# A change to a kernel

A Trainium2 kernel in raw Bass. Each change is traced through the code before it is run; then its result is given, and at the end why.

## The inputs

The reference program's inputs, by name, type and shape:

~~~text
x: float32 [64, 64, 512]
itok_B_0_7: int32 [64]
itok_B_0_6: int32 [64]
L0_cond_weights: float32 [8, 64, 64]
L0_ffn_w_gate_up: float32 [4096, 512]
L0_ffn_w_proj: float32 [512, 2048]
L1_cond_W: float32 [512, 512]
L1_cond_A: float32 [8, 16, 512]
L1_cond_Bm: float32 [8, 512, 16]
L1_cond_scalings: float32 [8]
L1_ffn_router_w: float32 [4096, 512]
L1_ffn_router_b: float32 [4096]
L1_ffn_expert_w: float32 [8, 512, 512]
L1_ffn_expert_b: float32 [8, 512]
~~~

## The kernel

This version passes the check below. Parts that the changes do not touch are left out, as marked.

~~~python
from contextlib import ExitStack
import concourse.bass as bass
from concourse import mybir
F32 = mybir.dt.float32
F32R = mybir.dt.float32r
BF16 = mybir.dt.bfloat16
I32 = mybir.dt.int32
U16 = mybir.dt.uint16
ALU = mybir.AluOpType
ACT = mybir.ActivationFunctionType
AX = mybir.AxisListType
P = 128
D = 512
DC = D // P
NB_SAMPLES = 64
C = 64
T = NB_SAMPLES * C
BLK = 512
SUB = BLK // P
NBLK = T // BLK
SPB = BLK // C
HID = 4 * D
HC = HID // P
GROUP = 64
E = 8
RANK = 16
NT = T // P
PT = 8
KT = 12
KD = 2
EPS = 1.1920928955078125e-07
SCALE_FLOOR = 1.0011717677116394e-08
UW = 2 * D
STEP = [128.0, 32.0, 8.0, 2.0]
UNITS = [u for j in range(HC) for u in ([("up", j), ("down", j // 2)] if j % 2 == 0 else [("up", j)])]
NU = len(UNITS)
def units_of(j):
    return [k for k, u in enumerate(UNITS) if u == ("up", j) or (j % 2 == 0 and u == ("down", j // 2))]
FRONT_AT = {1: ("t0",), 2: ("t1",), 3: ("xa",), 5: ("h0",), 7: ("h1",)}
RING = 6
AHEAD = 2
GU_ORDER = []
FIRST = ["q0", "q1", "mix0@0", "mix1@0", "q2"]
PAIRS = HC // 2
def quant_of(h):
    return [3 * h + 3, 3 * h + 4, 3 * h + 5] if h < PAIRS - 1 else []
for _h in range(PAIRS):
    _j = 2 * _h
    FIRST.append(f"gu{_j}@0")
    GU_ORDER.append((0, _j))
    if _h:
        FIRST.append(f"gu{_j - 2}@1")
        GU_ORDER.append((1, _j - 2))
    FIRST += [f"q{k}" for k in quant_of(_h)[:2]]
    FIRST.append(f"gu{_j + 1}@0")
    GU_ORDER.append((0, _j + 1))
    if _h:
        FIRST.append(f"gu{_j - 1}@1")
        GU_ORDER.append((1, _j - 1))
    else:
        FIRST += ["mix0@1", "mix1@1"]
    FIRST += [f"q{k}" for k in quant_of(_h)[2:]]
SECOND = ["ss"] + [f"gu{_j}" for _j in range(HC - AHEAD, HC)] + ["t0", "t1", "xa", "h0", "h1"]
GU_ORDER += [(1, _j) for _j in range(HC - AHEAD, HC)]
REST = ["mix0", "mix1", "ss"]
# ... lines 66 to 68 left out
TAIL = ["ss", "t0", "t1", "xa", "h0", "h1"]
KEPT = list(range(HC - RING, HC - 1))
SECOND_ORDER = KEPT + list(range(HC - RING)) + [HC - 1]
def second_slot(p):
    if p == HC - 1:
        return (HC - 1) % RING
    return KEPT[p % len(KEPT)] % RING
def use(i, name):
    if isinstance(i, int):
        if i < 2 and f"{name}@{i}" in FIRST:
            n = FIRST.index(f"{name}@{i}")
        elif i == 0:
            n = FIRST.index(name)
        elif i == 1:
            n = len(FIRST) + SECOND.index(name)
        elif i == NBLK:
            n = len(FIRST) + len(SECOND) + (NBLK - 2) * len(REST) + TAIL.index(name)
        else:
            n = len(FIRST) + len(SECOND) + (i - 2) * len(REST) + REST.index(name)
        return n, n
    base = len(FIRST) + len(SECOND) - 2 * len(REST) + REST.index(name)
    return i * len(REST) + base, base
def gu_count(i, j):
    return GU_ORDER.index((i, j)) if isinstance(i, int) and i < 2 else i * HC + j
def first_block(i):
    return isinstance(i, int) and i == 0
assert len(REST) % 2 == 0 and len(FIRST) % 2 == 0 and len(SECOND) % 2 == 0
def build(nc, x, idx7, idx6, cond_w, w_ffn, WcT, AT, Bt, scal, rwT, rb, ewT, eb, out):
    h_dram = nc.dram_tensor("h_scratch", (NT, P, DC, 2, P), F32, kind="Internal").ap()
    lead_dram = nc.dram_tensor("lead_scratch", (NT, P, D), F32, kind="Internal").ap()
    code_dram = nc.dram_tensor("code_scratch", (NT, P, 4 * D), BF16, kind="Internal").ap()
    hid_dram = nc.dram_tensor("hid_scratch", (HC - RING, P, BLK), F32, kind="Internal").ap()
    x1_dram = nc.dram_tensor("x1_scratch", (T, D), F32, kind="Internal").ap()
    root = ExitStack()
    with root:
        def sb(name, shape, dt, ctx=root):
            return ctx.enter_context(nc.sbuf_tensor(name, shape, dt))
        def pb(name, shape, ctx=root, dt=F32):
            return ctx.enter_context(nc.psum_tensor(name, shape, dt))
        def sem(name):
            return root.enter_context(nc.semaphore(name))
        ident = sb("ident", [P, P], F32)
        pa = ExitStack()
        wgu = sb("wgu", [P, DC, 2 * HID], F32R, pa)
        wpj = sb("wpj", [P, HC, D], F32R, pa)
        y_hi = sb("y_hi", [P, DC, BLK], F32R, pa)
        y_lo = sb("y_lo", [P, DC, BLK], F32R, pa)
        x_mix = sb("x_mix", [P, SUB, D], F32, pa)
        gate = sb("gate", [P, 2, BLK], F32, pa)
        hid = sb("hid", [P, 2, BLK], F32, pa)
        hid_hi = sb("hid_hi", [P, 2, BLK], F32R, pa)
        hid_lo = sb("hid_lo", [P, 2, BLK], F32R, pa)
        mixw = sb("mixw", [P, SUB, P], F32, pa)
        mixw1 = sb("mixw1", [P, SUB, P], F32, pa)
        hid1 = sb("hid1", [P, RING, BLK], F32, pa)
        group_mean = sb("group_mean", [P, P], BF16, pa)
        py = ExitStack()
        y1_hi = sb("y1_hi", [P, DC, BLK], F32R, py)
        y1_lo = sb("y1_lo", [P, DC, BLK], F32R, py)
        py.close()
        wc_hi = sb("wc_hi", [P, DC, D], F32R, pa)
        wc_lo = sb("wc_lo", [P, DC, D], F32R, pa)
        a_hi = sb("a_hi", [P, DC, P], F32R, pa)
        a_lo = sb("a_lo", [P, DC, P], F32R, pa)
        b_hi = sb("b_hi", [P, D], F32R, pa)
        b_lo = sb("b_lo", [P, D], F32R, pa)
        x_res = sb("x_res", [P, SUB, D], F32, pa)
        sq = sb("sq", [P, BLK], F32, pa)
        sumsq = sb("sumsq", [P, BLK], F32, pa)
        ones_col = sb("ones_col", [P, 1], F32, pa)
        var = sb("var", [P, SUB], F32, pa)
        inv = sb("inv", [P, SUB], F32, pa)
        minus_half = sb("minus_half", [P, SUB], F32, pa)
        subject_i = sb("subject_i", [1, NB_SAMPLES], I32, pa)
        idx_i = sb("idx_i", [P, NB_SAMPLES], I32, pa)
# ... lines 144 to 160 left out
        ht = sb("ht", [P, 2, 2, BLK], F32R, pa)
        slot = [pb(f"slot{s}", [P, 2, BLK], pa) for s in range(2)]
        pj = [pb(f"pj{s}", [P, D], pa) for s in range(SUB)]
        pa.close()
        pbc = ExitStack()
# ... lines 166 to 172 left out
        HO = D // 2
        bias_sb = sb("bias_sb", [P, 2, E, HO], F32, p2)
# ... lines 175 to 187 left out
        L = sb("L", [P, 2, E, HO], F32, p2)
# ... lines 189 to 212 left out
        dconst = sem("dconst")
# ... lines 214 to 222 left out
        mixw1_in = sem("mixw1_in")
        hid1_out = [sem(f"hid1_out{s}") for s in range(RING)]
        hid1_in = [sem(f"hid1_in{s}") for s in range(RING)]
        qraw_in = [sem(f"qraw_in{b}") for b in range(3)]
        filled = sem("filled")
        drained = sem("drained")
        act_half = sem("act_half")
        gate_ready = sem("gate_ready")
# ... lines 231 to 248 left out
        braw_in = sem("braw_in")
# ... lines 250 to 275 left out
        exp_step = sem("exp_step")
        out_done = [sem("out_done0"), sem("out_done1")]
        block = root.enter_context(nc.Block())
        A_USES = len(FIRST) + len(SECOND) + (NBLK - 2) * len(REST) + len(TAIL)
        def l1_use(l, name):
            return use(l + 1, name)
        def act_halves(i, k):
            if isinstance(i, int) and i == 0:
                return k
            return 2 + (i - 1) * 6 + k
        def l1_halves(l, k):
            if isinstance(l, int) and l == NBLK - 1:
                return 2 + (NBLK - 1) * 6 + k
            return act_halves(l + 1, 2 + k)
        XB = x.rearrange("(i s p) t -> i p s t", s=SUB, p=P)
        X1B = x1_dram.rearrange("(i s p) t -> i p s t", s=SUB, p=P)
        HB = h_dram.rearrange("(i s) p c v k -> i c v p s k", s=SUB)
        HT = h_dram.rearrange("n p c v k -> n p (c v k)")
        OT = out.rearrange("(n p) d -> n p d", p=P)
        X1T = x1_dram.rearrange("(n p) d -> n p d", p=P)
        EWT = ewT.rearrange("(c p) (e o) -> e p c o", p=P, o=D)
        def one(ap, i):
            if isinstance(i, int):
                return ap[i]
            names = " ".join("abcdef"[:len(ap.shape) - 1])
            return ap[bass.ds(i, 1)].rearrange(f"z {names} -> (z a) {names[2:]}"
                                               .replace("(z a)", "(z a)"))
        @block.sync
        def _(sp):
            def gather_mix(i, w, done):
                for q in range(SPB):
                    v = sp.value_load(subject_i[0:1, bass.ds(i * SPB + q, 1)], min_val=0, max_val=E - 1)
                    r = (q % 2) * C
                    sp.dma_start(w[r:r + C, q // 2, r:r + C],
                                 cond_w[bass.ds(v * C, C), :]).then_inc(done, 16)
            def load_h(n, u):
                sp.dma_start(hb[:, u, :, :, :].bitcast(F32).rearrange("p c v k -> p (c v k)"), one(HT, n)).then_inc(hb_in[u], 16)
            def keep_hid(j):
                sp.wait_ge(drained, use(1, f"gu{j}")[0] + 1)
                sp.dma_start(hid_dram[j], hid1[:, j % RING, :]).then_inc(hid1_out[j % RING], 16)
            def fetch_hid(r):
                p = len(KEPT) + r
                sp.wait_ge(hid1_out[r % RING], 16 * (r // RING + 1))
                sp.wait_ge(lo_ready, HC + r + 1)
                sp.wait_ge(sq_ready, HC + r + 1)
                sp.dma_start(hid1[:, second_slot(p), :], hid_dram[r]).then_inc(hid1_in[second_slot(p)], 16)
            sp.dma_start(subject_i[:, :], idx7).then_inc(subject_in, 16)
            sp.wait_ge(dconst, 2)
            sp.wait_ge(subject_in, 16)
            gather_mix(0, mixw, mixw_in)
            def load_raw(k):
                sp.wait_ge(q_in, 2 * (k - 2))
                sp.dma_start(q_raw[:, k % 3, :], w_ffn[k]).then_inc(qraw_in[k % 3], 16)
            load_raw(3)
            load_raw(4)
            sp.dma_start(x_res[:, :, :], one(XB, 1)).then_inc(xmix1_in, 16)
            gather_mix(1, mixw1, mixw1_in)
            sp.dma_start(hid1[:, RING - 2, :].rearrange("p (c n) -> p c n", c=DC),
                         AT.rearrange("(c p) n -> p c n", p=P)).then_inc(raw_small, 16)
            sp.dma_start(hid1[:, RING - 1, :], Bt).then_inc(raw_small, 16)
            sp.dma_start(idx_i[:, :], idx6).then_inc(small_in, 16)
            sp.dma_start(scal_sb[:, :], scal).then_inc(small_in, 16)
            for k in range(5, NU):
                load_raw(k)
                if k == 9:
                    sp.wait_ge(drained, use(1, "mix1")[0] + 1)
                    sp.dma_start(x_mix[:, :, :], WcT.rearrange("(c p) n -> p c n", p=P)).then_inc(raw_small, 16)
                    sp.dma_start(x_res[:, :, :], one(XB, 0)).then_inc(xres_in, 16)
                for j in range(HC - RING):
                    if k == units_of(j + RING)[0]:
                        keep_hid(j)
            for r in range(3):
                fetch_hid(r)
            sp.wait_ge(w_lo_ready, 3)
            sp.dma_start(x_mix[:, :, :], one(XB, 2)).then_inc(xmix_in, 16)
            gather_mix(2, mixw, mixw_in)
            for r in range(3, HC - RING):
                fetch_hid(r)
            with sp.Fori(3, NBLK) as i:
                mixed = sp.snap(use(i - 1, "mix1")[0] + 1)
                sp.wait_ge(drained, mixed)
                sp.dma_start(x_mix[:, :, :], one(XB, i)).then_inc(xmix_in, 16)
                gather_mix(i, mixw, mixw_in)
            sp.wait_ge(drained, use(NBLK - 1, "mix1")[0] + 1)
            sp.dma_start(bias_sb[:, :, :, :], rb).then_inc(braw_in, 16)
            sp.wait_ge(drained, use(NBLK - 1, f"gu{HC - 1}")[0] + 1)
            for e in range(E):
                sp.dma_start(rraw[:, e, :, :].rearrange("p c o -> p (c o)"), rwT[e]).then_inc(rraw_in[e], 16)
# ... lines 364 to 368 left out
            def spill_lead(n, u):
                sp.dma_start(one(lead_dram, n), lead[:, u, :]).then_inc(lead_out[u], 16)
            def spill_half(n, s):
                sp.dma_start(one(code_dram, n)[:, s * (2 * D):(s + 1) * (2 * D)],
                             half_code[:, s, :, :].bitcast(BF16).rearrange("p q n -> p (q n)")).then_inc(half_out[s], 16)
            def load_lead(n, u):
                sp.dma_start(lead_in[:, u, :], one(lead_dram, n)).then_inc(spill_in[u], 16)
            def load_halves(n):
                sp.dma_start(half_in[:, :, :, :].bitcast(BF16).rearrange("p s q n -> p (s q n)"), one(code_dram, n)).then_inc(half_in_done, 16)
            def spill(n, u, first, both, second):
                sp.wait_ge(joined, first)
                spill_half(n, 0)
                sp.wait_ge(lead_ready, both)
                spill_lead(n, u)
                sp.wait_ge(joined, second)
                spill_half(n, 1)
# ... lines 385 to 394 left out
            def tiles(m):
                left = [sp.snap(m * (2 * PT) + (u + 1) * PT) for u in range(2)]
                marks = [[sp.snap(m * 4 + (2 * u + k)) for k in (1, 2, 2)] for u in range(2)]
                for u in range(2):
                    sp.wait_ge(plane_filled, left[u])
                    load_h(m * 2 + (2 + u), u)
                    spill(m * 2 + u, u, *marks[u])
# ... lines 402 to 424 left out
            def ahead(n, u, wait):
                if isinstance(n, int) and n == 0:
                    sp.wait_ge(bias_step, 1)
                else:
                    sp.wait_ge(exp_step, wait)
                sp.dma_start(xin[:, u, :], one(X1T, n + 2)).then_inc(x1_in[u], 16)
            def ahead_choices(n, u, wait, ready):
                sp.wait_ge(decoded, ready)
                load_halves(n + 3)
                sp.wait_ge(summed, wait)
                load_lead(n + 3, 1 - u)
# ... lines 436 to 454 left out
        def _(pool):
            nc.gpsimd.iota(adapter_i[:, :], pattern=[[0, 1]], base=0, channel_multiplier=1).then_inc(consts, 1)
            nc.gpsimd.memset(ident[:, :], 0.0).then_inc(ident_ready, 1)
            pool.wait_ge(ident_ready, 1)
            nc.gpsimd.affine_select(out=ident[:, :], in_=ident[:, :], compare_op=ALU.not_equal, fill=1.0,
                                    base=0, pattern=[[-1, P]], channel_multiplier=1).then_inc(ident_ready, 1)
            nc.gpsimd.memset(minus_half[:, :], -0.5).then_inc(ident_ready, 1)
            pool.wait_ge(ident_ready, 3)
            def power(i):
                pool.wait_ge(drained, use(i + 1, "ss")[0] + 1)
                if not (isinstance(i, int) and i == 0):
                    pool.wait_ge(x1_ready, i * SUB)
                nc.gpsimd.tensor_tensor(inv[:, :], var[:, :], minus_half[:, :], ALU.pow).then_inc(inv_ready, 1)
            power(0)
            with pool.Fori(1, NBLK - 1) as i:
                power(i)
            power(NBLK - 1)
        @block.scalar
        def _(act):
            def small_weights():
                act.wait_ge(raw_small, 32)
                nc.scalar.activation(a_hi[:, :, :], hid1[:, RING - 2, :].rearrange("p (c n) -> p c n", c=DC), ACT.Copy).then_inc(w_hi_ready, 1)
                nc.scalar.activation(b_hi[:, :], hid1[:, RING - 1, :], ACT.Copy).then_inc(w_hi_ready, 1)
            def linear_weights():
                act.wait_ge(raw_small, 48)
                act.wait_ge(filled, use(1, f"gu{HC - 1}")[0] + 1)
                nc.scalar.activation(wc_hi[:, :, :], x_mix[:, :, :], ACT.Copy).then_inc(w_hi_ready, 1)
            def mix(i):
                y = y1_hi if isinstance(i, int) and i == 1 else y_hi
                for u in range(2):
                    n, s = use(i, f"mix{u}")
                    act.wait_ge(filled, n + 1)
                    nc.scalar.activation(y[:, 2 * u:2 * u + 2, :], slot[s % 2][:, :, :], ACT.Copy)\
                        .then_inc(act_half, 1)
            def quant_in(k):
                act.wait_ge(qraw_in[k % 3], 16 * (k // 3 + 1))
                if k >= 3:
                    act.wait_ge(q_done, k - 2)
                nc.scalar.activation(q_mag[:, k % 3, :], q_raw[:, k % 3, :], ACT.Abs).then_inc(q_in, 1)
                nc.scalar.activation(q_sign[:, k % 3, :], q_raw[:, k % 3, :], ACT.Sign).then_inc(q_in, 1)
            def quant_out(k):
                act.wait_ge(q_done, k + 1)
                what, j = UNITS[k]
                if what == "up":
                    nc.scalar.activation(wgu[:, :, 2 * j * P:(2 * j + 2) * P],
                                         q_res[:, k % 2, :].rearrange("p (c k) -> p c k", c=DC), ACT.Copy).then_inc(w_done, 1)
                else:
                    nc.scalar.activation(wpj[:, 2 * j:2 * j + 2, :],
                                         q_res[:, k % 2, :].rearrange("p (c k) -> p c k", c=2), ACT.Copy).then_inc(w_done, 1)
            def silu(i, j):
                n, s = use(i, f"gu{j}")
                act.wait_ge(filled, n + 1)
                if isinstance(i, int) and i < 2:
                    k = gu_count(i, j)
                    if k >= 2:
                        act.wait_ge(drained, use(GU_ORDER[k - 2][0], f"gu{GU_ORDER[k - 2][1]}")[0] + 1)
                else:
                    k = j
                    act.wait_ge(drained, (use(i, f"gu{j - 2}")[0] if j >= 2 else use(i, "mix0")[0]) + 1)
                nc.scalar.activation(gate[:, k % 2, :], slot[s % 2][:, 0, :], ACT.Silu).then_inc(gate_ready, 1)
            def high(i, j, h):
                if not (first_block(i) and j < 2):
                    act.wait_ge(proj_done, i * HC + (j - 1))
                nc.scalar.activation(hid_hi[:, j % 2, :], h, ACT.Copy).then_inc(hi_ready, 1)
            def square(i, j, h):
                if not (first_block(i) and j == 0):
                    act.wait_ge(ss_ready, i * HC + j)
                nc.scalar.activation(sq[:, :], h, ACT.Square).then_inc(sq_ready, 1)
            def high_and_square(i, j, h):
                high(i, j, h)
                square(i, j, h)
            hid_square = square
            def hidden(i, j, square=True):
                act.wait_ge(drained, use(i, f"gu{j}")[0] + 1)
                high(i, j, hid[:, j % 2, :])
                if square:
                    hid_square(i, j, hid[:, j % 2, :])
            def second_hidden(p):
                j = SECOND_ORDER[p]
                if j in KEPT or j == HC - 1:
                    act.wait_ge(drained, use(1, f"gu{j}")[0] + 1)
                else:
                    act.wait_ge(hid1_in[second_slot(p)], 16 * (j // len(KEPT) + 1))
                high_and_square(1, p, hid1[:, second_slot(p), :])
            def turn(l, u):
                n, s = l1_use(l, f"t{u}")
                act.wait_ge(filled, n + 1)
                nc.scalar.activation(x1t_hi[:, 2 * u:2 * u + 2, :], slot[s % 2][:, :, :], ACT.Copy).then_inc(act_half, 1)
                if u == 1 and not (isinstance(l, int) and l == NBLK - 1):
                    act.wait_ge(x1_stored, (l + 1) * 16)
                    act.dma_start(x_res[:, :, :], one(XB, l + 1)).then_inc(xres_in, 16)
            def adapt(l):
                act.wait_ge(xa_masked, l + 1)
                nc.scalar.activation(xa_hi[:, :], xa[:, :], ACT.Copy).then_inc(xa_hi_ready, 1)
            def copy_h(l, u):
                n, s = l1_use(l, f"h{u}")
                act.wait_ge(filled, n + 1)
                if u == 1:
                    act.wait_ge(h_stored, l * 128 + 64)
                nc.scalar.activation(ht[:, :, 0, :], slot[s % 2][:, :, :], ACT.Copy).then_inc(act_half, 1)
            def send_h(l, u):
                n, s = l1_use(l, f"h{u}")
                act.wait_ge(drained, n + 1)
                for b in range(2):
                    for v in range(2):
                        dst = HB[l, 2 * u + b, v] if isinstance(l, int) else \
                            HB[bass.ds(l, 1), 2 * u + b, v].rearrange("z p s k -> (z p) s k")
                        act.dma_start(dst, ht[:, b, v, :].bitcast(F32).rearrange("p (s k) -> p s k", k=P))\
                            .then_inc(h_stored, 16)
            def store_h(l, u):
                copy_h(l, u)
                send_h(l, u)
            def store_x1(i):
                act.wait_ge(x1_ready, (i + 1) * SUB)
                act.dma_start(one(X1B, i), x_res[:, :, :]).then_inc(x1_stored, 16)
            act.dma_start(q_raw[:, 0, :], w_ffn[0]).then_inc(qraw_in[0], 16)
# ... lines 571 to 638 left out
            def split_router(e):
                act.wait_ge(rraw_in[e], 16)
                nc.scalar.activation(rw_hi[:, e, :, :], rraw[:, e, :, :], ACT.Copy).then_inc(rhi, 1)
            def seed(s, b):
                nc.scalar.activation(plane[b][:, :, :], bias_sb[:, s, 2 * b:2 * b + 2, :], ACT.Copy).then_inc(seeded, 1)
            act.wait_ge(proj_done, NBLK * HC)
            split_router(0)
# ... lines 646 to 664 left out
            def evacuate(n, s, planes=range(4)):
                for b in planes:
                    act.wait_ge(plane_filled, n * PT + (4 * s + b + 1))
                    nc.scalar.activation(L[:, s, 2 * b:2 * b + 2, :], plane[b][:, :, :], ACT.Copy).then_inc(evac, 1)
                    if not (isinstance(n, int) and n == NT - 1 and s == 1):
                        act.wait_ge(evac, n * PT + (4 * s + b + 1))
                        seed(1 - s, b)
            def stand(n, s):
                act.wait_ge(tour, n * (2 * KT) + (s + 1) * KT)
                if not isinstance(n, int) or n * 2 + s > 1:
                    act.wait_ge(joined, n * 2 + (s - 1))
                flat = L[:, s, :, :].rearrange("p e n -> p (e n)")
                nc.scalar.activation(sgn[:, s, :], flat, ACT.Sign).then_inc(signs, 1)
                act.wait_ge(signs, n * 2 + (s + 1))
                for q in range(4):
                    at = slice(2 * q * HO, (2 * q + 2) * HO)
                    nc.scalar.activation(sgn[:, s, at].bitcast(U16), sgn[:, s, at], ACT.Relu,
                                         scale=255.0 * STEP[q], bias=step_col[:, q:q + 1]).then_inc(placed, 1)
            def router(n, u):
                evacuate(n, 0)
                if not (isinstance(n, int) and n == 0):
                    stand(n - 1, 1)
                evacuate(n, 1)
                stand(n, 0)
            def weigh(n, u, trip):
                act.wait_ge(spill_in[u], trip * 16 + 16)
                if not (isinstance(n, int) and n < 2):
                    act.wait_ge(summed, n * E - E)
                nc.scalar.activation(wts[:, u, 0, :], lead_in[:, u, :], ACT.Sigmoid).then_inc(w_ready, 1)
                nc.scalar.activation(wts[:, u, 1, :], lead_in[:, u, :], ACT.Sigmoid, scale=-1.0).then_inc(w_ready, 1)
# ... lines 695 to 709 left out
            def split_expert(e):
                act.wait_ge(eraw_in[e], 16)
                nc.scalar.activation(ew_hi[:, e, :, :], eraw[:, e, :, :], ACT.Copy).then_inc(ehi, 1)
            evacuate(NT - 1, 0)
            stand(NT - 2, 1)
# ... lines 715 to 726 left out
            def store(n, u):
                act.wait_ge(exp_step, n * E + E)
                act.dma_start(one(OT, n), res[:, u, :]).then_inc(out_done[u], 16)
            def load_h(n, u):
                act.dma_start(hb[:, u, :, :, :].bitcast(F32).rearrange("p c v k -> p (c v k)"), one(HT, n)).then_inc(hb_in[u], 16)
            def seed_expert(n, e):
                act.wait_ge(exp_step, n * E + (e + 1))
                nc.scalar.activation(ex[e][:, :], eb_sb[:, e, :], ACT.Copy).then_inc(ex_seeded, 1)
            act.wait_ge(eb_in, 16)
            with act.Fori(0, NT // 2 - 1) as m:
                for u in range(2):
                    weigh(m * 2 + (u + 2), u, m + 1)
                    for e in range(E):
                        seed_expert(m * 2 + u, e)
                    store(m * 2 + u, u)
                    load_h(m * 2 + (u + 2), u)
            for e in range(E):
                seed_expert(NT - 2, e)
            store(NT - 2, 0)
            store(NT - 1, 1)
        @block.vector
        def _(dve):
            nc.vector.memset(mixw[:, :, :], 0.0).then_inc(dconst, 1)
            nc.vector.memset(mixw1[:, :, :], 0.0).then_inc(dconst, 1)
            nc.vector.memset(ones_col[:, :], 1.0).then_inc(dconst, 1)
            nc.vector.memset(group_mean[:, :], 0.0).then_inc(dconst, 1)
            dve.wait_ge(dconst, 4)
            for g in range(P // GROUP):
                o = slice(g * GROUP, (g + 1) * GROUP)
                nc.vector.memset(group_mean[o, o], 1.0 / GROUP).then_inc(dconst, 1)
            def small_weights():
                dve.wait_ge(w_hi_ready, 2)
                nc.vector.tensor_tensor(a_lo[:, :, :], hid1[:, RING - 2, :].rearrange("p (c n) -> p c n", c=DC),
                                        a_hi[:, :, :].bitcast(F32), ALU.subtract).then_inc(w_lo_ready, 1)
                nc.vector.tensor_tensor(b_lo[:, :], hid1[:, RING - 1, :], b_hi[:, :].bitcast(F32), ALU.subtract).then_inc(w_lo_ready, 1)
                dve.wait_ge(small_in, 32)
                dve.wait_ge(consts, 1)
                nc.vector.tensor_scalar(adapter_i[:, :], adapter_i[:, :], 4, None, ALU.logical_shift_right).then_inc(lm, 1)
                nc.vector.tensor_copy(lmask[:, :], idx_i[:, :]).then_inc(lm, 1)
                dve.wait_ge(lm, 2)
                nc.vector.tensor_copy(adapter_f[:, :], adapter_i[:, :]).then_inc(lm, 1)
                dve.wait_ge(lm, 3)
                nc.vector.tensor_scalar(lmask[:, :], lmask[:, :], adapter_f[:, 0:1], scal_sb[:, 0:1],
                                        ALU.is_equal, ALU.mult).then_inc(lm, 1)
            def linear_weights():
                dve.wait_ge(w_hi_ready, 3)
                nc.vector.tensor_tensor(wc_lo[:, :, :], x_mix[:, :, :], wc_hi[:, :, :].bitcast(F32), ALU.subtract).then_inc(w_lo_ready, 1)
            def mix(i):
                hi, lo = (y1_hi, y1_lo) if isinstance(i, int) and i == 1 else (y_hi, y_lo)
                for u in range(2):
                    n, s = use(i, f"mix{u}")
                    dve.wait_ge(act_half, act_halves(i, u) + 1)
                    nc.vector.tensor_tensor(lo[:, 2 * u:2 * u + 2, :], slot[s % 2][:, :, :],
                                            hi[:, 2 * u:2 * u + 2, :].bitcast(F32), ALU.subtract).then_inc(drained, 1)
            def quant_scale(k):
                n, s = use(0, f"q{k}")
                dve.wait_ge(filled, n + 1)
                nc.vector.tensor_scalar(q_scale[:, :], slot[s % 2][:, :, :].rearrange("p a n -> p (a n)"),
                                        SCALE_FLOOR, None, ALU.max).then_inc(drained, 1)
            def quant_gap(k):
                n, s = use(0, f"q{k}")
                mag, res_k = q_mag[:, k % 3, :], q_res[:, k % 2, :]
                dve.wait_ge(drained, n + 1)
                nc.vector.tensor_tensor(q_gap[:, :], q_scale[:, :], mag, ALU.subtract).then_inc(q_step, 1)
                if k >= 2:
                    dve.wait_ge(w_done, k - 1)
                dve.wait_ge(q_step, 4 * k + 1)
                nc.vector.tensor_tensor(res_k, q_gap[:, :], mag, ALU.add).then_inc(q_step, 1)
            def quant_sign(k):
                mag, sign, res_k = q_mag[:, k % 3, :], q_sign[:, k % 3, :], q_res[:, k % 2, :]
                dve.wait_ge(q_step, 4 * k + 2)
                nc.vector.tensor_tensor(q_gap[:, :], q_gap[:, :], mag, ALU.is_lt).then_inc(q_step, 1)
                dve.wait_ge(q_step, 4 * k + 3)
                nc.vector.tensor_tensor(res_k, res_k, q_gap[:, :], ALU.mult).then_inc(q_step, 1)
                dve.wait_ge(q_step, 4 * k + 4)
                dve.wait_ge(q_in, 2 * k + 2)
                nc.vector.tensor_tensor(res_k, res_k, sign, ALU.mult).then_inc(q_done, 1)
            def quant(k):
                quant_scale(k)
                quant_gap(k)
                quant_sign(k)
            def product(i, j):
                n, s = use(i, f"gu{j}")
                dve.wait_ge(gate_ready, gu_count(i, j) + 1)
                if not (first_block(i) and j < 2):
                    dve.wait_ge(sq_ready, i * HC + (j - 1))
                    dve.wait_ge(lo_ready, i * HC + (j - 1))
                g = gu_count(i, j) % 2 if isinstance(i, int) else j % 2
                nc.vector.tensor_tensor(hid[:, j % 2, :], gate[:, g, :], slot[s % 2][:, 1, :], ALU.mult).then_inc(drained, 1)
            def second_product(j):
                n, s = use(1, f"gu{j}")
                dve.wait_ge(gate_ready, gu_count(1, j) + 1)
                if j in (RING - 2, RING - 1):
                    dve.wait_ge(w_lo_ready, 2)
                if j >= RING:
                    dve.wait_ge(hid1_out[j % RING], 16 * (j // RING))
                nc.vector.tensor_tensor(hid1[:, j % RING, :], gate[:, gu_count(1, j) % 2, :], slot[s % 2][:, 1, :],
                                        ALU.mult).then_inc(drained, 1)
            def low(i, j, h):
                dve.wait_ge(hi_ready, i * HC + (j + 1))
                if not (first_block(i) and j < 2):
                    dve.wait_ge(proj_done, i * HC + (j - 1))
                nc.vector.tensor_tensor(hid_lo[:, j % 2, :], h, hid_hi[:, j % 2, :].bitcast(F32),
                                        ALU.subtract).then_inc(lo_ready, 1)
            def squares(i, j):
                dve.wait_ge(sq_ready, i * HC + (j + 1))
                if j == 0:
                    if not first_block(i):
                        dve.wait_ge(filled, use(i, "ss")[0] + 1)
                    nc.vector.tensor_copy(sumsq[:, :], sq[:, :]).then_inc(ss_ready, 1)
                else:
                    dve.wait_ge(ss_ready, i * HC + j)
                    nc.vector.tensor_tensor(sumsq[:, :], sumsq[:, :], sq[:, :], ALU.add).then_inc(ss_ready, 1)
            def low_and_squares(i, j, h):
                low(i, j, h)
                squares(i, j)
            def hidden(i, j):
                product(i, j)
                low_and_squares(i, j, hid[:, j % 2, :])
            def second_hidden(p):
                low_and_squares(1, p, hid1[:, second_slot(p), :])
            def finish(i):
                n, s = use(i + 1, "ss")
                dve.wait_ge(filled, n + 1)
                dve.wait_ge(proj_done, (i + 1) * HC)
                if not (isinstance(i, int) and i == 0):
                    dve.wait_ge(inv_ready, i)
                nc.vector.tensor_scalar(var[:, :], slot[s % 2][:, 0, 0:SUB], 1.0 / HID, EPS, ALU.mult, ALU.add).then_inc(drained, 1)
                dve.wait_ge(inv_ready, i + 1)
                dve.wait_ge(xres_in, 16 * (i + 1))
                for k in range(SUB):
                    nc.vector.scalar_tensor_tensor(x_res[:, k, :], pj[k][:, :], inv[:, k:k + 1], x_res[:, k, :],
                                                   ALU.mult, ALU.add).then_inc(x1_ready, 1)
            def turn(l, u):
                n, s = l1_use(l, f"t{u}")
                dve.wait_ge(act_half, l1_halves(l, u) + 1)
                nc.vector.tensor_tensor(x1t_lo[:, 2 * u:2 * u + 2, :], slot[s % 2][:, :, :],
                                        x1t_hi[:, 2 * u:2 * u + 2, :].bitcast(F32), ALU.subtract).then_inc(drained, 1)
            def adapt(l):
                n, s = l1_use(l, "xa")
                dve.wait_ge(filled, n + 1)
                if isinstance(l, int):
                    m = lmask[:, l * SPB:(l + 1) * SPB]
                else:
                    m = lmask[:, bass.ds(l * SPB, SPB)]
                nc.vector.tensor_tensor(xa[:, :].rearrange("p (b c) -> p b c", c=C),
                                        slot[s % 2][:, 0, :].rearrange("p (b c) -> p b c", c=C),
                                        m.unsqueeze(2).to_broadcast([P, SPB, C]), ALU.mult).then_inc(xa_masked, 1)
                dve.wait_ge(xa_hi_ready, l + 1)
                nc.vector.tensor_tensor(xa_lo[:, :], xa[:, :], xa_hi[:, :].bitcast(F32), ALU.subtract).then_inc(drained, 1)
            def split_h(l, u):
                n, s = l1_use(l, f"h{u}")
                dve.wait_ge(act_half, l1_halves(l, 2 + u) + 1)
                nc.vector.tensor_tensor(ht[:, :, 1, :], slot[s % 2][:, :, :], ht[:, :, 0, :].bitcast(F32),
                                        ALU.subtract).then_inc(drained, 1)
            quant(0)
            quant(1)
# ... lines 884 to 940 left out
            def split_router(e):
                dve.wait_ge(rhi, e + 1)
                nc.vector.tensor_tensor(rw_lo[:, e, :, :], rraw[:, e, :, :], rw_hi[:, e, :, :].bitcast(F32),
                                        ALU.subtract).then_inc(rlo, 1)
            finish(NBLK - 1)
            split_router(0)
# ... lines 947 to 960 left out
            FIELD = 0x7F800000
            FOLD = 0x7B80
            def join(n, s):
                dve.wait_ge(placed, n * 8 + 4 * (s + 1))
                if not (isinstance(n, int) and n == 0):
                    dve.wait_ge(half_out[s], n * 16)
                bits = sgn[:, s, :].bitcast(U16).rearrange("p (e n) -> p e n", e=E)
                tt(half_code[:, s, :, :], bits[:, 0:4, :], bits[:, 4:8, :], ALU.bitwise_or).then_inc(joined, 1)
            def decode(n, k):
# ... lines 970 to 978 left out
                dve.wait_ge(dec, n * 4 + 3)
                tt(digits[:, 1, :], digits[:, 1, :], digits[:, 0, :], ALU.subtract).then_inc(dec, 1)
                dve.wait_ge(dec, n * 4 + 4)
                if not (isinstance(n, int) and n < 2):
                    dve.wait_ge(summed, n * E - E)
                upper = digits[:, :, :].bitcast(U16).rearrange("p a (n b) -> p a n b", b=2)[:, :, :, 1]
                nc.vector.tensor_scalar(code_in[:, u, :, :].bitcast(U16), upper, FOLD, None,
                                        ALU.bitwise_and).then_inc(decoded, 1)
            def half(n, s, u, trip, joins=True):
                cnt = [0]
                def step(ins):
                    ins.then_inc(tour, 1)
                    cnt[0] += 1
                def after(k):
                    dve.wait_ge(tour, n * (2 * KT) + (s * KT + k))
# ... lines 994 to 1016 left out
                if s == 0 and not (isinstance(n, int) and n < 2):
                    dve.wait_ge(lead_out[u], trip * 16)
                tt(lead[:, u, s * HO:(s + 1) * HO], m1[:, :], m2[:, :], ALU.subtract).then_inc(lead_ready, 1)
            def router(n, u, trip):
                half(n, 0, u, trip)
                half(n, 1, u, trip)
            def total(n, e, k):
                if e == 0:
                    dve.wait_ge(w_ready, n * 2 + 2)
                    dve.wait_ge(decoded, n + 1)
                if not (isinstance(n, int) and n == 0 and e == 0):
                    dve.wait_ge(summed, n * E + e)
                nc.vector.scalar_tensor_tensor(
                    lead_in[:, k % 2, :].bitcast(BF16).rearrange("p (a n) -> p a n", a=2), code_in[:, k % 2, :, :], float(2 ** (E - e)), wts[:, k % 2, :, :],
                    ALU.is_equal, ALU.mult, accum_out=c_ring[:, k, e:e + 1]).then_inc(summed, 1)
# ... lines 1032 to 1050 left out
            def split_expert(e):
                dve.wait_ge(ehi, e + 1)
                nc.vector.tensor_tensor(ew_lo[:, e, :, :], eraw[:, e, :, :], ew_hi[:, e, :, :].bitcast(F32),
                                        ALU.subtract).then_inc(elo, 1)
            for e in range(3):
                split_expert(e)
            half(NT - 1, 1, 1, NT // 2 - 1)
            split_expert(3)
            split_expert(4)
# ... lines 1060 to 1062 left out
            def bias(n, e, k, trip):
                u = k % 2
                if e == 0:
                    dve.wait_ge(x1_in[u], trip * 16)
                    dve.wait_ge(summed, n * E + E)
                else:
                    dve.wait_ge(bias_step, n * E + e)
                nc.vector.scalar_tensor_tensor(acc[:, u, :], eb_sb[:, e, :], c_ring[:, k, e:e + 1],
                                               (xin if e == 0 else acc)[:, u, :], ALU.mult, ALU.add).then_inc(bias_step, 1)
# ... lines 1072 to 1087 left out
            def tile(n, k, pair):
                for e in range(E):
                    expert(n, e, k, pair)
                    if not isinstance(n, int) or n + 2 < NT:
                        if e == 0:
                            decode(n + 2, (k + 2) % 4)
                        total(n + 2, e, (k + 2) % 4)
# ... lines 1095 to 1104 left out
        @block.tensor
        def _(pe):
            mm = nc.tensor.matmul
            def take(n):
                if not (isinstance(n, int) and n < 2):
                    pe.wait_ge(drained, n - 1)
            def mix(i):
                second = isinstance(i, int) and i == 1
                if second:
                    pe.wait_ge(xmix1_in, 16)
                    pe.wait_ge(mixw1_in, 16 * SPB)
                else:
                    pe.wait_ge(xmix_in, 16 if first_block(i) else i * 16)
                    pe.wait_ge(mixw_in, 16 * SPB if first_block(i) else i * (16 * SPB))
                data, w = (x_res, mixw1) if second else (x_mix, mixw)
                for u in range(2):
                    n, s = use(i, f"mix{u}")
                    take(n)
                    for b in range(2):
                        c = 2 * u + b
                        for k in range(SUB):
                            last = mm(slot[s % 2][:, b, k * P:(k + 1) * P], data[:, k, c * P:(c + 1) * P], w[:, k, :],
                                      start=True, stop=True)
                    last.then_inc(filled, 1)
            def quant(k):
                n, s = use(0, f"q{k}")
                take(n)
                pe.wait_ge(q_in, 2 * k + 1)
                for b in range(2):
                    last = mm(slot[s % 2][:, b, :], group_mean[:, :], q_mag[:, k % 3, b * D:(b + 1) * D], start=True, stop=True)
                last.then_inc(filled, 1)
            def gu(i, j):
                n, s = use(i, f"gu{j}")
                take(n)
                if j == 0:
                    pe.wait_ge(drained, use(i, "mix1")[0] + 1)
                if first_block(i):
                    pe.wait_ge(w_done, UNITS.index(("up", j)) + 1)
                hi, lo = (y1_hi, y1_lo) if isinstance(i, int) and i == 1 else (y_hi, y_lo)
                for g in range(2):
                    r = 2 * j + g
                    for c in range(DC):
                        for v, y in enumerate((hi, lo)):
                            last = mm(slot[s % 2][:, g, :], wgu[:, c, r * P:(r + 1) * P], y[:, c, :],
                                      start=(c == 0 and v == 0), stop=(c == DC - 1 and v == 1))
                last.then_inc(filled, 1)
            def proj(i, j, w=None):
                w = j if w is None else w
                pe.wait_ge(lo_ready, i * HC + (j + 1))
                if first_block(i):
                    pe.wait_ge(w_done, UNITS.index(("down", j // 2)) + 1)
                if j == 0 and not first_block(i):
                    pe.wait_ge(x1_ready, i * SUB)
                for k in range(SUB):
                    for v, h in enumerate((hid_hi, hid_lo)):
                        last = mm(pj[k][:, :], h[:, j % 2, k * P:(k + 1) * P], wpj[:, w, :],
                                  start=(j == 0 and v == 0), stop=(j == HC - 1 and v == 1))
                last.then_inc(proj_done, 1)
            def squares(i):
                n, s = use(i + 1, "ss")
                take(n)
                pe.wait_ge(ss_ready, (i + 1) * HC)
                for k in range(SUB):
                    last = mm(slot[s % 2][:, 0, k:k + 1], sumsq[:, k * P:(k + 1) * P], ones_col[:, :], start=True, stop=True)
                last.then_inc(filled, 1)
            def turn(l, u):
                pe.wait_ge(x1_ready, (l + 1) * SUB)
                n, s = l1_use(l, f"t{u}")
                take(n)
                for b in range(2):
                    c = 2 * u + b
                    for k in range(SUB):
                        last = nc.tensor.transpose(slot[s % 2][:, b, k * P:(k + 1) * P],
                                                   x_res[:, k, c * P:(c + 1) * P], ident[:, :])
                last.then_inc(filled, 1)
            def adapt(l):
                n, s = l1_use(l, "xa")
                take(n)
                pe.wait_ge(drained, l1_use(l, "t1")[0] + 1)
                prods = [(w, y, c) for c in range(DC) for w, y in ((a_hi, x1t_hi), (a_hi, x1t_lo), (a_lo, x1t_hi))]
                for q, (w, y, c) in enumerate(prods):
                    last = mm(slot[s % 2][:, 0, :], w[:, c, :], y[:, c, :], start=(q == 0), stop=(q == len(prods) - 1))
                last.then_inc(filled, 1)
            def linear(l, u):
                n, s = l1_use(l, f"h{u}")
                take(n)
                for b in range(2):
                    o = slice((2 * u + b) * P, (2 * u + b + 1) * P)
                    q = 0
                    for c in range(DC):
                        for w, y in ((wc_hi, x1t_hi), (wc_hi, x1t_lo), (wc_lo, x1t_hi)):
                            mm(slot[s % 2][:, b, :], w[:, c, o], y[:, c, :], start=(q == 0), stop=False)
                            q += 1
                    if u == 0 and b == 0:
                        pe.wait_ge(drained, l1_use(l, "xa")[0] + 1)
                    mm(slot[s % 2][:, b, :], b_hi[:, o], xa_hi[:, :], start=False, stop=False)
                    mm(slot[s % 2][:, b, :], b_hi[:, o], xa_lo[:, :], start=False, stop=False)
                    last = mm(slot[s % 2][:, b, :], b_lo[:, o], xa_hi[:, :], start=False, stop=True)
                last.then_inc(filled, 1)
            pe.wait_ge(dconst, 4 + P // GROUP)
            quant(0)
            quant(1)
            mix(0)
            quant(2)
            for h in range(PAIRS):
                j = 2 * h
                more = h < PAIRS - 1
                gu(0, j)
                if h:
                    gu(1, j - 2)
                if more:
                    quant(3 * h + 3)
                if h:
                    proj(0, j - 1)
                if more:
                    quant(3 * h + 4)
                gu(0, j + 1)
                if h:
                    gu(1, j - 1)
                else:
                    mix(1)
                proj(0, j)
                if more:
                    quant(3 * h + 5)
            pe.wait_ge(ident_ready, 2)
            proj(0, HC - 1)
            squares(0)
            for j in range(HC - AHEAD, HC):
                gu(1, j)
            for p in range(HC - 1):
# ... lines 1235 to 1241 left out
                if p == 9:
                    linear(0, 1)
            with pe.Fori(2, NBLK) as i:
                mix(i)
                proj(i - 1, HC - 1)
# ... lines 1247 to 1261 left out
            def group(n, u, trip, s, b, first=False):
                o = slice(s * HO, (s + 1) * HO)
                if s == 0 and b == 0:
                    pe.wait_ge(hb_in[u], trip * 16 + 16)
                if first and s == 0:
                    pe.wait_ge(rlo, 2 * b + 2)
                pe.wait_ge(seeded, n * PT + (4 * s + b + 1))
                w = slice(2 * b, 2 * b + 2)
                for c in range(DC):
                    mm(plane[b][:, :, :], hb[:, u, c, 0, :], rw_hi[:, w, c, o], start=False, stop=False,
                       skip_group_check=True)
                    mm(plane[b][:, :, :], hb[:, u, c, 1, :], rw_hi[:, w, c, o], start=False, stop=False,
                       skip_group_check=True)
                    last = mm(plane[b][:, :, :], hb[:, u, c, 0, :], rw_lo[:, w, c, o], start=False, stop=True,
                              skip_group_check=True)
                last.then_inc(plane_filled, 1)
            def router(n, u, trip):
                for s in range(2):
                    for b in range(4):
                        group(n, u, trip, s, b)
# ... lines 1282 to 1297 left out
            def experts(m, u, first=False):
                pe.wait_ge(hb_in[u], (m + NT // 2) * 16 + 16)
                for e in range(E):
                    if first:
                        if e >= 4:
                            pe.wait_ge(evac, NT * PT - 3 + e - 4)
                        pe.wait_ge(elo, e + 1)
                    else:
                        pe.wait_ge(ex_seeded, m * (2 * E) + (u * E - E + e + 1))
                    for c in range(DC):
                        mm(ex[e][:, :], hb[:, u, c, 0, :], ew_hi[:, e, c, :], start=(first and c == 0), stop=False,
# ... lines 1309 to 1311 left out
                        last = mm(ex[e][:, :], hb[:, u, c, 0, :], ew_lo[:, e, c, :], start=False, stop=(c == DC - 1),
                                  skip_group_check=True)
                    last.then_inc(ex_filled, 1)
            experts(0, 0, first=True)
            experts(0, 1)
# ... lines 1317 to 1319 left out
def kernel(**inputs):
# ... lines 1321 to 1343 left out
    for name, a in laid_out.items():
        a = np.ascontiguousarray(a)
        arrays[f"in_{name}"] = a
        args.append(nc.dram_tensor(f"in_{name}", a.shape, mybir.dt.from_np(a.dtype), kind="ExternalInput").ap())
    args.append(nc.dram_tensor("out_0", (T, D), F32, kind="ExternalOutput").ap())
# ... lines 1349 to 1352 left out
~~~

## The check

Each version is built for the chip and then run in the instruction-level simulator with its race detector on. The run must end, and the outputs must be finite and agree with the reference within bounds. A version can fail by a data race, a semaphore race, a deadlock, NaN or inf, wrong values, a read of memory that it has not written, or a refusal by the build. The simulator fills memory that was never written with NaN and refuses most reads of bytes that still belong to an earlier tile.

## Change 1, to the kernel above

~~~diff
--- before.py
+++ after.py
@@ -118,8 +118,8 @@
         hid = sb("hid", [P, 2, BLK], F32, pa)
         hid_hi = sb("hid_hi", [P, 2, BLK], F32R, pa)
         hid_lo = sb("hid_lo", [P, 2, BLK], F32R, pa)
-        mixw = sb("mixw", [P, SUB, P], F32, pa)
-        mixw1 = sb("mixw1", [P, SUB, P], F32, pa)
+        mixw = sb("mixw", [P, SUB, C], F32, pa)
+        mixw1 = sb("mixw1", [P, SUB, C], F32, pa)
         hid1 = sb("hid1", [P, RING, BLK], F32, pa)
         group_mean = sb("group_mean", [P, P], BF16, pa)
         py = ExitStack()
@@ -294,6 +294,8 @@
         OT = out.rearrange("(n p) d -> n p d", p=P)
         X1T = x1_dram.rearrange("(n p) d -> n p d", p=P)
         EWT = ewT.rearrange("(c p) (e o) -> e p c o", p=P, o=D)
+        def mixed(y, u):
+            return y[:, 2 * u:2 * u + 2, :].rearrange("p c (k h d) -> p h (c k) d", h=2, d=C)
         def one(ap, i):
             if isinstance(i, int):
                 return ap[i]
@@ -306,7 +308,7 @@
                 for q in range(SPB):
                     v = sp.value_load(subject_i[0:1, bass.ds(i * SPB + q, 1)], min_val=0, max_val=E - 1)
                     r = (q % 2) * C
-                    sp.dma_start(w[r:r + C, q // 2, r:r + C],
+                    sp.dma_start(w[r:r + C, q // 2, :],
                                  cond_w[bass.ds(v * C, C), :]).then_inc(done, 16)
             def load_h(n, u):
                 sp.dma_start(hb[:, u, :, :, :].bitcast(F32).rearrange("p c v k -> p (c v k)"), one(HT, n)).then_inc(hb_in[u], 16)
@@ -320,7 +322,6 @@
                 sp.wait_ge(sq_ready, HC + r + 1)
                 sp.dma_start(hid1[:, second_slot(p), :], hid_dram[r]).then_inc(hid1_in[second_slot(p)], 16)
             sp.dma_start(subject_i[:, :], idx7).then_inc(subject_in, 16)
-            sp.wait_ge(dconst, 2)
             sp.wait_ge(subject_in, 16)
             gather_mix(0, mixw, mixw_in)
             def load_raw(k):
@@ -484,7 +485,7 @@
                 for u in range(2):
                     n, s = use(i, f"mix{u}")
                     act.wait_ge(filled, n + 1)
-                    nc.scalar.activation(y[:, 2 * u:2 * u + 2, :], slot[s % 2][:, :, :], ACT.Copy)\
+                    nc.scalar.activation(mixed(y, u), slot[s % 2][:, :, :].rearrange("p h (q d) -> p h q d", d=C), ACT.Copy)\
                         .then_inc(act_half, 1)
             def quant_in(k):
                 act.wait_ge(qraw_in[k % 3], 16 * (k // 3 + 1))
@@ -746,11 +747,9 @@
             store(NT - 1, 1)
         @block.vector
         def _(dve):
-            nc.vector.memset(mixw[:, :, :], 0.0).then_inc(dconst, 1)
-            nc.vector.memset(mixw1[:, :, :], 0.0).then_inc(dconst, 1)
             nc.vector.memset(ones_col[:, :], 1.0).then_inc(dconst, 1)
             nc.vector.memset(group_mean[:, :], 0.0).then_inc(dconst, 1)
-            dve.wait_ge(dconst, 4)
+            dve.wait_ge(dconst, 2)
             for g in range(P // GROUP):
                 o = slice(g * GROUP, (g + 1) * GROUP)
                 nc.vector.memset(group_mean[o, o], 1.0 / GROUP).then_inc(dconst, 1)
@@ -776,8 +775,8 @@
                 for u in range(2):
                     n, s = use(i, f"mix{u}")
                     dve.wait_ge(act_half, act_halves(i, u) + 1)
-                    nc.vector.tensor_tensor(lo[:, 2 * u:2 * u + 2, :], slot[s % 2][:, :, :],
-                                            hi[:, 2 * u:2 * u + 2, :].bitcast(F32), ALU.subtract).then_inc(drained, 1)
+                    nc.vector.tensor_tensor(mixed(lo, u), slot[s % 2][:, :, :].rearrange("p h (q d) -> p h q d", d=C),
+                                            mixed(hi, u).bitcast(F32), ALU.subtract).then_inc(drained, 1)
             def quant_scale(k):
                 n, s = use(0, f"q{k}")
                 dve.wait_ge(filled, n + 1)
@@ -1123,8 +1122,11 @@
                     for b in range(2):
                         c = 2 * u + b
                         for k in range(SUB):
-                            last = mm(slot[s % 2][:, b, k * P:(k + 1) * P], data[:, k, c * P:(c + 1) * P], w[:, k, :],
-                                      start=True, stop=True)
+                            at = slice((b * SUB + k) * C, (b * SUB + k + 1) * C)
+                            for half in range(2):
+                                rows = slice(half * C, (half + 1) * C)
+                                last = mm(slot[s % 2][:, half, at], data[rows, k, c * P:(c + 1) * P], w[rows, k, :],
+                                          start=True, stop=True)
                     last.then_inc(filled, 1)
             def quant(k):
                 n, s = use(0, f"q{k}")
@@ -1201,7 +1203,7 @@
                     mm(slot[s % 2][:, b, :], b_hi[:, o], xa_lo[:, :], start=False, stop=False)
                     last = mm(slot[s % 2][:, b, :], b_lo[:, o], xa_hi[:, :], start=False, stop=True)
                 last.then_inc(filled, 1)
-            pe.wait_ge(dconst, 4 + P // GROUP)
+            pe.wait_ge(dconst, 2 + P // GROUP)
             quant(0)
             quant(1)
             mix(0)
~~~

### Trace

1. Hunks in order.
 - `mixw`, `mixw1`: `[P, SUB, P]` to `[P, SUB, C]`, F32, inside stack `pa`.
 - New helper `mixed(y, u)`: a view of `y_hi/y_lo/y1_hi/y1_lo`.
 - `gather_mix`: destination becomes `w[r:r + C, q // 2, :]`.
 - Sync loses `wait_ge(dconst, 2)`.
 - Scalar `mix` and vector `mix`: 4-dim views of slot and y.
 - Vector loses two memsets; its `dconst` wait goes 4 to 2.
 - PE `mix`: each 128-row matmul becomes two 64-row matmuls into `slot[.., half, at]`.
 - PE's wait goes from `4 + P // GROUP` to `2 + P // GROUP`.

2. Counts on `dconst`. Increments are now ones_col 1, group_mean 2, then two block memsets 3 and 4. `dve.wait_ge(dconst, 2)` still covers the zero fill before the blocks are written. PE waits for 2+2=4, the full total. The removed sync wait ordered the gather after the zero fill of mixw; that fill is gone. Any `dconst` use in left-out lines cannot be judged.

3. Who writes every byte of the smaller mixw? For q=0, rows 0..63, k=0, all 64 columns; q=1, rows 64..127, k=0; q=7, rows 64..127, k=3. Eight gathers cover 128 rows x 4 x 64 columns, and PE waits `16 * SPB`=128. Nothing unwritten is read. Refilling `mixw` for i>=3 still waits for the previous mix1 to drain, and block 2's fill waits for `w_lo_ready` 3, which follows block 0 by far.

4. Are the values the same? Formerly column k*128+r+d of chunk c came only from rows r..r+63, the rest of w being zero. Now u=0, b=1, k=2, half=1 puts the result at `slot[:, 1, 384:448]`, since (4+2)*64=384. `mixed` splits 512 into k=4, h=2, d=64 and orders h, (c k), d: h=1, index 6 is c=1, k=2, column 2*128+64. This is the old place. Strides for (c k) are 512 and 128, and 4*128=512, so they merge. The last trip, b=1, k=3, ends at 512, filling each bank exactly. Both operands are [P,2,8,64], with three free dims. The vector scalar/state page of the Trainium skill describes tensor_tensor as taking three 3-D patterns, partitions being separate, so the shape is plausible. Only one input is PSUM, and F32R/F32 bitcast keeps 4 bytes.

5. Do the two row tiles collide in PSUM? `slot` is [P, 2, 512] F32, so each value of `half` is one 2 KiB bank. Rows 0..63 always write bank 0, rows 64..127 always bank 1. The Trainium skill's PSUM page warns of different row tiles in one bank and quadrant; these stay apart. All use start=True and nothing accumulates across them, so clearing bits harms no data. `filled` sits on the last half-1 matmul; the TensorE page gives matmuls completing in program order, so bank 0 is finished too. `take(n)` protects earlier slot contents.

6. Names: `mixed = sp.snap(...)` inside the sync function is a local of that function only. Scalar and vector functions see the helper from `build`. No clash.

7. The remaining place is the allocation. mixw and mixw1 shrink from 2048 to 1024 bytes each, so everything after them in `pa` moves down by 2048 bytes. After `pa.close()`, the later stack starts again from the same base. Do later buffers rely on what lies underneath? Offsets in KiB from the base after `ident`: wgu 0-64, wpj 64-96, y_hi 96-104, y_lo 104-112, x_mix 112-120, gate 120-124, hid 124-128, hid_hi 128-132, hid_lo 132-136. Old: mixw 136-138, mixw1 138-140, hid1 140-152, group_mean 152-152.25, wc_hi 152.25-160.25. New: mixw 136-137, mixw1 137-138, hid1 138-150, group_mean 150-150.25, wc_hi 150.25-158.25, wc_lo above it.

8. `bias_sb` is [P, 2, 8, 256] F32, or 16384 bytes. Its load waits only `drained` for `use(NBLK - 1, "mix1")`, issued while block 7 still runs gu, proj and linear. Which old bytes are dead then? x_mix gives just 8 KiB, with y_lo live below and gate above. mixw, mixw1 and hid1 give 2+2+12 = 16 KiB, exactly the size, and the wait is exactly the moment when mixw dies.

9. Does the order of declarations point to 136? Before `bias_sb`, lines 166-172 are left out. By their indices, `rw_hi[:, w, c, o]` and `rw_lo` span E*DC*D*4 = 64 KiB each, and `hb` is 2*DC*2*P*4 = 8 KiB. 64+64+8 = 136 KiB, whatever the order of the three. If those stand before `bias_sb`, as its size and wait suggest, it occupies 136-152 in both versions. That is inference, since the declarations are not printed.

10. Follow it. Old: 136-152 ends 256 bytes below wc_hi. New: wc_hi begins at 150.25, so `bias_sb` covers its first 1.75 KiB (1792 bytes), part of `wc_hi[:, 0, :]`. That tensor is read by PE in `linear(l, u)` as `w[:, c, o]` with c=0, for l=6 and for l=7. The DMA `sp.dma_start(bias_sb..., rb)` waits for nothing from linear: linear(6) comes after mix1 of block 7 drained. So a DMA write and the matmul reads of linear(6) share bytes with no order between them. linear(7) could also compute from bias data, but the race is met first.

11. Do other late overlays shift? Everything in `pa` above mixw sits 2 KiB lower against the later stack, so buffers loaded early there face the same question; their addresses are left out. y1_hi/wc_hi and y1_lo/wc_lo move together, and `py` closes before them, so that pair is unchanged. Total space shrinks, so no refusal for space is expected.

12. Weighing: the matmul split, the views, the bank use and the counters all hold. The fault is in the moved base of the persistent weights: `bias_sb` is expected to land on live `wc_hi`, ordered only by the mix1 drain. It is certain on every schedule if the inferred base of 136 KiB is right; the left-out declarations keep some doubt. The forecast is a data race between the bias load and the last linear matmuls.

Verdict before the run: it fails with a data race (chance of passing: 27 in 100).

### Result

The version failed with a data race.

~~~text
RaceCondition: Single-core race (core 0)
READ(wc_hi) without proper synchronization with prior op WRITE(bias_sb) that updates braw_in to 16, but this READ only waited on braw_in >= 0. The prior op is SDMA packets on HWDGE queue of SP (qSPDynamicHW) engines 0,1,2,3,4,5,6,7,8,9,10,11,12,13,14,15 (#119 on engine 0).
Prior Instruction I-746 :  SP DMACopy wait:S[drained]>=188 out=[dt.float32@bias_sb_set:[[4096, 128], [1, 4096]]] in=[dt.float32@in_rb_set:[[4096, 128], [1, 4096]]] queue=qSPDynamicHW mode=Copy oob_is_err=True cce_op=AluOpType.bypass single_packet=False ant_dge_precooked=True  update:S[braw_in]+=16
Current Instruction I-6871 :  PE Matmult wait:S[drained]>=R[PE_tmp_6868] out=[dt.float32@slot0_set:[[1024, 128], [1, 512]]] in=[dt.float32r@x1t_hi_set:[[2048, 128], [1, 512]], dt.float32r@wc_hi_set:[[2048, 128], [1, 128]]] start_tensor_calc=True stop_tensor_calc=False tile_size=(128, 128) tile_position=(0, 0) 
~~~

## Trying a fix

Steps 7 to 10 found this: `bias_sb`'s SP write, waiting only `drained>=188`, block 7's mix1, overlaps `wc_hi`, read by PE without waiting on `braw_in`. A 2 KiB spacer beside the halved tensors restores every later address; delaying the bias load would leave other likely overlays shifted.

~~~diff
--- before.py
+++ after.py
@@ -121,4 +121,5 @@
         mixw = sb("mixw", [P, SUB, C], F32, pa)
         mixw1 = sb("mixw1", [P, SUB, C], F32, pa)
+        mix_gap = sb("mix_gap", [P, 2 * SUB * C // 4, 4], F32, pa)
         hid1 = sb("hid1", [P, RING, BLK], F32, pa)
         group_mean = sb("group_mean", [P, P], BF16, pa)
~~~

The spacer holds 512 F32 values, 2048 bytes per partition, exactly what the two smaller tensors gave up. `hid1`, `wc_hi` and all later tensors of `pa` return to the addresses of the passing kernel, and the space total equals the old one. The spacer is never accessed. What remains is a value error in the split matmuls that the race may have hidden, though trace steps 3 to 5 support them. Chance of passing: 92 in 100.

The patched version passed the check.

The run confirms that restoring the addresses removes the race and that the split matmuls and views give right values; the patched version was not run on a chip. The patch cures the fault by making the bytes disjoint again, with the bias load's wait unchanged. It gives up the 2 KiB per partition that the change had freed, held by the unused `mix_gap`. That other overlays had shifted rests on left-out lines.

## Why change 1 failed

The deciding rule is from the message and code: shared bytes need an order between the DMA write and the PE reads. Before the change the layout alone protected these lines, since the two buffers shared no byte. A chip would be harmed: the bytes really are shared, and bias values can replace weights read by the last linear matmuls. That was not run on a chip.

The trace in hindsight. The forecast was right. Step 10 decided it, on the layout of steps 7 to 9.

Step 11 is false in a detail: "Everything in `pa` above mixw sits 2 KiB lower". `mixw1` moves from 138 to 137 KiB, which is 1 KiB; only what follows it moves by 2.

Step 9 rested on left-out lines 166 to 172 and inferred the 136 KiB base. The message confirms that `bias_sb` and `wc_hi` overlap, though not the 1792 bytes. It prints 4096 elements per partition, matching step 8's 16384 bytes. Its start flag agrees with the c=0 read of step 10.

Step 10's "could also compute from bias data" is the same overlap seen in the values; the patched version lacks it. The patched version keeps the split matmuls, views and counts of steps 2 to 5, and it passed.

To carry over. When a buffer changes size in a stack whose addresses a later stack reuses, recompute the start of every buffer declared after it. Then compare each one still in use with the early accesses of the later stack, and check that where bytes are shared a wait orders the two.
